# A change to a kernel

A Trainium2 kernel in Tile. Each change is traced through the code before it is run; then its result is given, and at the end why.

## The reference

~~~python
import numpy as np
import jax
import jax.numpy as jnp
def _softmax(x, axis=-1):
    return jax.nn.softmax(x, axis=axis)
def _gelu(x):
    return jax.nn.gelu(x, approximate=True)
def _silu(x):
    return jax.nn.silu(x)
def _sigmoid(x):
    return jax.nn.sigmoid(x)
def _layernorm(x, axis=-1, eps=1e-05):
    m = jnp.mean(x, axis=axis, keepdims=True)
    v = jnp.var(x, axis=axis, keepdims=True)
    return (x - m) / jnp.sqrt(v + eps)
def _scatter_add(tgt, idx, src, axis=0):
    return tgt.at[idx].add(src)
def _segment_sum(src, seg, n):
    return jax.ops.segment_sum(src, seg, n)
kernel_name = 'mk_flamingo_gated_d1_seqx_r4_e39b7e'
def setup_inputs(seed: int=0):
    np.random.seed(seed)
    _w = jnp.asarray
    def _rec_inputs():
        import jax
        import jax.numpy as jnp
        _rk = jax.random.key(seed)
        x = -0.000929 + 1 * jax.random.normal(jax.random.fold_in(_rk, 1), (8, 512, 256), jnp.float32)
        _lenS = 512 - jax.random.randint(jax.random.fold_in(_rk, 7), (8,), 0, max(1, 512 // 4) + 1, jnp.int32)
        _lenS2 = 1601 - jax.random.randint(jax.random.fold_in(_rk, 8), (8,), 0, max(1, 1601 // 4) + 1, jnp.int32)
        _ctx_1024P = jax.random.normal(jax.random.fold_in(_rk, 11), (8, 16, 256), jnp.float32)
        _ctx_1024c = jax.random.dirichlet(jax.random.fold_in(_rk, 511), 0.3 * jnp.ones((16,), jnp.float32), (8, 1601))
        _ctx_1024t = jnp.einsum('bsk,bkd->bsd', _ctx_1024c, _ctx_1024P)
        _ctx_1024t = _ctx_1024t * jax.lax.rsqrt(jnp.mean(jnp.square(_ctx_1024t)) + 1e-12) * 0.953939
        ctx_1024 = -1.52775e-05 + 0.999936 * (_ctx_1024t + 0.3 * jax.random.normal(jax.random.fold_in(_rk, 611), (8, 1601, 256), jnp.float32))
        _g = jax.random.normal(jax.random.fold_in(_rk, 9001), (2, 1), jnp.float32)
        _g = jnp.sign(_g) * jnp.maximum(jnp.abs(_g), 1.0) + (_g == 0) * 1.0
        g_xattn = _g[0]
        g_ffn = _g[1]
        return (x, ctx_1024, g_xattn, g_ffn)
    x, ctx_1024, g_xattn, g_ffn = _rec_inputs()
    def _L0_xattn_setup():
        import jax, jax.numpy as jnp
        import numpy as np
        B, N, L, D, H = (8, 128, 1024, 256, 16)
        key = jax.random.key(seed)
        ks = jax.random.split(key, 7)
        s = 1.0 / np.sqrt(D)
        return {'q': jax.random.normal(ks[0], (B, N, D), dtype=jnp.float32), 'k': jax.random.normal(ks[1], (B, L, D), dtype=jnp.float32), 'v': jax.random.normal(ks[2], (B, L, D), dtype=jnp.float32), 'Wq': jax.random.normal(ks[3], (D, D), dtype=jnp.float32) * s, 'Wk': jax.random.normal(ks[4], (D, D), dtype=jnp.float32) * s, 'Wv': jax.random.normal(ks[5], (D, D), dtype=jnp.float32) * s, 'Wo': jax.random.normal(ks[6], (D, D), dtype=jnp.float32) * s}
    _L0_xattn_all = _L0_xattn_setup()
    _L0_xattn_in = {k: v for k, v in _L0_xattn_all.items() if k in ('Wq', 'Wk', 'Wv', 'Wo')}
    del _L0_xattn_all
    def _L0_ffn_setup():
        import jax, jax.numpy as jnp
        import numpy as np
        N_EXPERTS = 8
        TOP_K = 2
        key = jax.random.key(seed)
        k1, k2, k3, k4 = jax.random.split(key, 4)
        B, T, C, H, E = (2, 512, 256, 1024, N_EXPERTS)
        x = jax.random.normal(k1, (B, T, C), dtype=jnp.float32)
        router_w = jax.random.normal(k2, (E, C), dtype=jnp.float32) * 0.02
        w1 = jax.random.normal(k3, (E, C, H), dtype=jnp.float32) * (1.0 / np.sqrt(C))
        w2 = jax.random.normal(k4, (E, H, C), dtype=jnp.float32) * (1.0 / np.sqrt(H))
        return {'x': x, 'router_w': router_w, 'w1': w1, 'w2': w2}
    _L0_ffn_all = _L0_ffn_setup()
    _L0_ffn_in = {k: v for k, v in _L0_ffn_all.items() if k in ('router_w', 'w1', 'w2')}
    del _L0_ffn_all
    return {'x': x, 'ctx_1024': ctx_1024, 'g_xattn': g_xattn, 'g_ffn': g_ffn, 'L0_xattn_Wq': _L0_xattn_in['Wq'], 'L0_xattn_Wk': _L0_xattn_in['Wk'], 'L0_xattn_Wv': _L0_xattn_in['Wv'], 'L0_xattn_Wo': _L0_xattn_in['Wo'], 'L0_ffn_router_w': _L0_ffn_in['router_w'], 'L0_ffn_w1': _L0_ffn_in['w1'], 'L0_ffn_w2': _L0_ffn_in['w2']}
def reference(x, ctx_1024, g_xattn, g_ffn, L0_xattn_Wq, L0_xattn_Wk, L0_xattn_Wv, L0_xattn_Wo, L0_ffn_router_w, L0_ffn_w1, L0_ffn_w2):
    import jax
    import jax.numpy as jnp
    def _L0_xattn_ref(q, k, v, Wq, Wk, Wv, Wo):
        import jax, jax.numpy as jnp
        import numpy as np
        B, N, L, D, H = (8, 128, 1024, 256, 16)
        Bq, Nq, Dm = q.shape
        Lk = k.shape[1]
        Hh = H
        Dh = Dm // Hh
        scale = Dm ** (-0.5)
        qh = (q @ Wq.T).reshape(Bq, Nq, Hh, Dh).transpose(0, 2, 1, 3)
        kh = (k @ Wk.T).reshape(Bq, Lk, Hh, Dh).transpose(0, 2, 1, 3)
        vh = (v @ Wv.T).reshape(Bq, Lk, Hh, Dh).transpose(0, 2, 1, 3)
        attn = jnp.einsum('bhnc,bhlc->bhnl', qh * scale, kh)
        attn = jax.nn.softmax(attn, axis=2)
        attn = attn / jnp.sum(attn, axis=-1, keepdims=True)
        out = jnp.einsum('bhnl,bhlc->bhnc', attn, vh)
        out = out.transpose(0, 2, 1, 3).reshape(Bq, Nq, Dm)
        return out @ Wo.T
    def _L0_ffn_ref(x, router_w, w1, w2):
        import jax, jax.numpy as jnp
        import numpy as np
        N_EXPERTS = 8
        TOP_K = 2
        B, T, C = x.shape
        E = N_EXPERTS
        xf = x.reshape(-1, C)
        logits = jnp.einsum('nc,ec->ne', xf, router_w)
        probs = jax.nn.softmax(logits, axis=-1)
        top_w, top_i = jax.lax.top_k(probs, TOP_K)
        top_w = top_w / jnp.sum(top_w, axis=-1, keepdims=True)
        comb = jnp.einsum('nk,nke->ne', top_w, jax.nn.one_hot(top_i, E, dtype=xf.dtype))
        h = jax.nn.gelu(jnp.einsum('nc,ech->enh', xf, w1), approximate=False)
        y = jnp.einsum('enh,ehc->enc', h, w2)
        out = jnp.einsum('ne,enc->nc', comb, y)
        return out.reshape(B, T, C)
    x = x + jnp.tanh(g_xattn[0]) * _L0_xattn_ref(_layernorm(x, axis=-1), ctx_1024, ctx_1024, L0_xattn_Wq, L0_xattn_Wk, L0_xattn_Wv, L0_xattn_Wo)
    x = x + jnp.tanh(g_ffn[0]) * _L0_ffn_ref(_layernorm(x, axis=-1), L0_ffn_router_w, L0_ffn_w1, L0_ffn_w2)
    return x
_drawn_inputs = setup_inputs
def setup_inputs(seed=0):
    import zlib
    import numpy as np
    out = dict(_drawn_inputs(seed))
    spreads = {}
    factors = {}
    for name, (base, spread) in spreads.items():
        noise = np.random.default_rng([zlib.crc32(name.encode()), seed]).standard_normal(out[name].shape)
        drawn = base * np.exp(spread * noise) if base else spread * noise
        out[name] = jnp.asarray(drawn.astype(out[name].dtype))
    for name, factor in factors.items():
        out[name] = (out[name] * factor).astype(out[name].dtype)
    return out
~~~

## The kernel

This version passes the check below.

~~~python
from contextlib import ExitStack
import concourse.bass as bass
import concourse.tile as tile
from concourse import mybir
from concourse._compat import with_exitstack
F32 = mybir.dt.float32
F32R = mybir.dt.float32r
I32 = mybir.dt.int32
U32 = mybir.dt.uint32
AF = mybir.ActivationFunctionType
ALU = mybir.AluOpType
AX = mybir.AxisListType
PS = bass.MemoryType.PSUM
DR = bass.MemoryType.DRAM
N, D, L, H, DH = 512, 256, 1601, 16, 16
E, HID = 8, 1024
NLT = 13
LP = 1602
CH = [(0, 384), (384, 384), (768, 384), (1152, 450)]
AHEAD = 3
BLK = 256
EPS = 1e-5
class Ordered:
    def __init__(self, tc, eng):
        self._tc, self._eng, self._last = tc, eng, None
    def pin(self):
        new, kind = [], self._eng.engine
        for i in reversed(self._tc.nc.cur_bb.bb.instructions):
            if i.engine == kind:
                if i.name == self._last:
                    break
                new.append(i)
            if len(new) > 24:
                break
        dep = mybir.DependencyInfo(mybir.DependencyClass.NoSync, mybir.DependencyReason.DATA)
        for i in reversed(new):
            if self._last is not None:
                self._tc.add_manual_dep(i, self._last, dep, reason="program order")
            self._last = i.name
    def __getattr__(self, name):
        f = getattr(self._eng, name)
        def g(*a, **k):
            r = f(*a, **k)
            self.pin()
            return r
        return g
@with_exitstack
def gated_xattn_moe(ctx: ExitStack, tc, x, ctxT, g1, g2, wqT, wkT, wvT, woT, rwT, w1, w2, cmat, crow, out):
    nc = tc.nc
    pe, ve, ac, po, sp = (Ordered(tc, e) for e in (nc.tensor, nc.vector, nc.scalar, nc.gpsimd, nc.sync))
    B = x.shape[0]
    T = B * N
    CAP = T
    NROW = E * CAP + BLK
    NBLK = (2 * T + E * (BLK - 1)) // BLK
    xnt = nc.dram_tensor("xn_table", (T + 128, D), F32).ap()
    lst = nc.dram_tensor("slot_list", (NROW, 2), I32).ap()
    const = ctx.enter_context(tc.tile_pool(name="const", bufs=1))
    actx = ExitStack()
    w = actx.enter_context(tc.tile_pool(name="w", bufs=1))
    dpool = actx.enter_context(tc.tile_pool(name="dscr", bufs=2, space=DR))
    cpool = actx.enter_context(tc.tile_pool(name="ctx", bufs=2))
    kstp = actx.enter_context(tc.tile_pool(name="kst", bufs=2))
    ktp = actx.enter_context(tc.tile_pool(name="kt", bufs=4))
    xp = actx.enter_context(tc.tile_pool(name="xp", bufs=1))
    sm = actx.enter_context(tc.tile_pool(name="sm", bufs=4))
    ep = actx.enter_context(tc.tile_pool(name="ep", bufs=3))
    sps = actx.enter_context(tc.tile_pool(name="sps", bufs=3, space=PS))
    avp = actx.enter_context(tc.tile_pool(name="avp", bufs=1, space=PS))
    mps = actx.enter_context(tc.tile_pool(name="mps", bufs=1, space=PS))
    XT, CT = {}, {}
    def load_x(b):
        xt = xp.tile([128, 4, D], F32, name=f"x{b}", tag="x")
        sp.dma_start(out=xt, in_=x[b].rearrange("(t p) d -> p t d", p=128))
        XT[b] = xt
    def load_ct(b, c):
        o, n = CH[c]
        ct = cpool.tile([128, 2, 450], F32, name=f"ct{b}_{c}", tag="ct")
        sp.dma_start(out=ct[:, :, 0:n], in_=ctxT[b].rearrange("(k p) l -> p k l", p=128)[:, :, o:o + n])
        CT[b, c] = ct
    ws = {}
    def load_w(nm, src, tmp=None):
        t = xp.tile([128, 2, D], F32, name="w" + nm, tag=tmp) if tmp else w.tile([128, 2, D], F32, name="w" + nm)
        sp.dma_start(out=t, in_=src.rearrange("(k p) f -> p k f", p=128))
        ws[nm] = t
    load_ct(0, 0)
    load_w("k", wkT, "an")
    load_w("v", wvT, "xnT2")
    load_ct(0, 1)
    load_x(0)
    ident = const.tile([128, 128], F32, name="ident")
    sp.dma_start(out=ident, in_=cmat[0])
    load_w("q", wqT)
    upper = const.tile([128, 128], F32, name="upper")
    sp.dma_start(out=upper, in_=cmat[1])
    rows = const.tile([128, 3, 64], F32, name="rows")
    sp.dma_start(out=rows, in_=crow)
    tg = const.tile([128, 2], F32, name="tg")
    sp.dma_start(out=tg[:, 0:1], in_=g1.rearrange("(a b) -> a b", a=1).to_broadcast([128, 1]))
    sp.dma_start(out=tg[:, 1:2], in_=g2.rearrange("(a b) -> a b", a=1).to_broadcast([128, 1]))
    load_w("o", woT)
    rw = w.tile([128, 2, E], F32, name="rw")
    sp.dma_start(out=rw, in_=rwT.rearrange("(k p) e -> p k e", p=128))
    iota8 = rows[:, 0, 0:E]
    ebase = rows[:, 1, 0:E]
    iotab = rows[:, 2, 0:NBLK]
    pidf = rows[:, 0, 63:64]
    mhalf = const.tile([128, 4], F32, name="mhalf")
    po.memset(mhalf, -0.5)
    ones = const.tile([128, 128], F32, name="ones")
    cum = const.tile([128, E], F32, name="cum")
    NV = 3
    qzs, vxs, vps = [], [], []
    for i in range(4):
        t = w.tile([128, 4, N], F32R, name=f"qz{i}")
        qzs.append(t)
    for i in range(2):
        t = w.tile([128, NLT, H, DH + 1], F32, name=f"vx{i}")
        vxs.append(t)
    for i in range(NV):
        t = w.tile([128, 4, 32], F32, name=f"vp{i}")
        vps.append(t)
    def zero_q(i):
        ve.memset(qzs[i].rearrange("p a n -> p (a n)").bitcast(F32), 0.0)
    def setup_rest():
        blank = xp.tile([128, 4, D], F32, name="blank", tag="an")
        z = blank[:, 3, :]
        po.memset(z, 0.0)
        li = blank.rearrange("p a d -> p (a d)")[:, 0:NROW // 64].bitcast(I32).rearrange("p (a c) -> p a c", c=2)
        ve.memset(li.rearrange("p a c -> p (a c)"), 0)
        ve.tensor_scalar(li[:, :, 0], li[:, :, 0], pidf, float(T), ALU.add, ALU.add)
        sp.dma_start(out=lst.rearrange("(a p) c -> p a c", p=128), in_=li)
        sp.dma_start(out=xnt[T:T + 128, :], in_=z)
        sp.dma_start(out=out[T:T + 128, :], in_=z)
    def misc(name):
        t = mps.tile([128, 512], F32, name=name, tag="misc")
        return t
    def ln_stats(src, nm):
        st = sm.tile([128, 4, 6], F32, name="st" + nm, tag="st", bufs=2)
        mv = sm.tile([128, 4, 2], F32, name="mv" + nm, tag="mv", bufs=2)
        for t in range(4):
            ve.bn_stats(st[:, t, :], src[:, t, :])
            if t:
                ve.bn_aggr(mv[:, t - 1, :], st[:, t - 1, :])
            yield "ev", 0.4
        ve.bn_aggr(mv[:, 3, :], st[:, 3, :])
        return mv
    def ln_apply(mv, src, dst, nm, gap=1):
        rs = sm.tile([128, 4], F32, name="rs" + nm, tag="rs", bufs=2)
        ng = sm.tile([128, 4], F32, name="nm" + nm, tag="nmn", bufs=2)
        po.tensor_scalar(rs, mv[:, :, 1], EPS, None, ALU.add)
        po.tensor_scalar(ng, mv[:, :, 0], -1.0, None, ALU.mult)
        yield "wait", gap
        po.tensor_tensor(rs, rs, mhalf, ALU.pow)
        for t in range(4):
            yield "wait", gap
            po.tensor_scalar(dst[:, t, :], src[:, t, :], ng[:, t:t + 1], rs[:, t:t + 1], ALU.add, ALU.mult)
        yield "wait", gap
    def transposed(src, dst, nm):
        for k in range(2):
            yield "pe", 0.5
            ps = misc(f"{nm}_{k}")
            for t in range(4):
                pe.transpose(ps[:, 128 * t:128 * t + 128], src[:, t, 128 * k:128 * k + 128], ident)
            yield "ev", 0.6
            ve.tensor_copy(dst[:, k, :], ps)
    class Lane:
        def __init__(self):
            self.q, self.req, self.ready, self.at = [], None, 0, -1
    posts, preps, back = Lane(), Lane(), Lane()
    lock = [None]
    def advance(lane):
        while lane.q:
            try:
                lane.req = next(lane.q[0])
                return
            except StopIteration:
                lane.q.pop(0)
                lane.req = None
    def add(lane, g):
        lane.q.append(g)
        if lane.req is None:
            advance(lane)
    evac_at = [-1]
    dve = [0.0]
    def fill(slot, pe_left, ev_rate):
        dve[0] = min(dve[0] + ev_rate, 0.6)
        moved = True
        while moved:
            moved = False
            for lane in ([lock[0], back] if lock[0] else [posts, preps, back]):
                if lane.req is None or lane.ready > slot:
                    continue
                kind, c = lane.req
                if kind == "wait":
                    lane.ready = slot + c
                    advance(lane)
                    moved = True
                    break
                if kind == "until":
                    if not c():
                        continue
                    advance(lane)
                    moved = True
                    break
                if kind == "pe" and pe_left >= c and evac_at[0] < slot:
                    pe_left -= c
                    advance(lane)
                    lane.at = slot
                    lock[0] = lane
                    moved = True
                    break
                if kind in ("ev", "ea") and (kind == "ea" or dve[0] > 0) and lane.at < slot:
                    if kind == "ev":
                        dve[0] -= c
                    advance(lane)
                    if lock[0] is lane:
                        lock[0] = None
                        evac_at[0] = slot
                    moved = True
                    break
    open_splits = [0]
    def split_store(src, dst, n, dram):
        po.tensor_scalar(dst[:, 0, 0:n], src[:, 0:n], 1.0, 0.0, ALU.mult, ALU.add)
        yield "wait", 1
        po.tensor_tensor(dst[:, 1, 0:n], src[:, 0:n], dst[:, 0, 0:n].bitcast(F32), ALU.subtract)
        open_splits[0] -= 1
        yield "wait", 2
        sp.dma_start(out=dram, in_=dst[:, :, 0:n].bitcast(F32))
    def stage(b, nm, ps, n, scale, dram):
        if b == 0:
            qs = kstp.tile([128, 2, N], F32R, name="s" + nm, tag="kst")
            if scale == 1.0:
                ac.copy(qs[:, 0, 0:n], ps[:, 0:n])
                ve.tensor_tensor(qs[:, 1, 0:n], ps[:, 0:n], qs[:, 0, 0:n].bitcast(F32), ALU.subtract)
            else:
                ac.activation(qs[:, 0, 0:n], ps[:, 0:n], AF.Copy, scale=scale)
                ve.scalar_tensor_tensor(qs[:, 1, 0:n], ps[:, 0:n], scale, qs[:, 0, 0:n].bitcast(F32), ALU.mult, ALU.subtract)
            sp.dma_start(out=dram, in_=qs[:, :, 0:n].bitcast(F32))
        else:
            qr = kstp.tile([128, N], F32, name="r" + nm, tag="kraw")
            ac.activation(qr[:, 0:n], ps[:, 0:n], AF.Copy, scale=scale)
            qs = kstp.tile([128, 2, N], F32R, name="s" + nm, tag="kst")
            open_splits[0] += 1
            add(back, split_store(qr, qs, n, dram))
    def split_ct(b, c, gap):
        n = CH[c][1]
        ct = CT.pop((b, c))
        cs = cpool.tile([128, 2, 2, 450], F32R, name=f"cs{b}_{c}", tag="cs")
        if not gap:
            ac.copy(cs[:, 0, :, 0:n], ct[:, :, 0:n])
            ve.tensor_tensor(cs[:, 1, :, 0:n], ct[:, :, 0:n], cs[:, 0, :, 0:n].bitcast(F32), ALU.subtract)
        else:
            for k in range(2):
                yield "wait", gap
                po.tensor_scalar(cs[:, 0, k, 0:n], ct[:, k, 0:n], 1.0, 0.0, ALU.mult, ALU.add)
                yield "wait", gap
                po.tensor_tensor(cs[:, 1, k, 0:n], ct[:, k, 0:n], cs[:, 0, k, 0:n].bitcast(F32), ALU.subtract)
        yield "wait", gap
        CS[b, c] = cs
    CS = {}
    KD, QD = {}, {}
    def prep_q(b):
        xt = XT[b]
        yield "ev", 0.4
        mv = yield from ln_stats(xt, f"a{b}")
        yield from ln_apply(mv, xt, xt, f"a{b}", 1 if b else 0)
        xnT = xp.tile([128, 2, N], F32, name=f"xnT{b}", tag="xnT")
        yield from transposed(xt, xnT, f"tp{b}")
        qd = dpool.tile([2, D, N], F32, name=f"qd{b}", tag="qd")
        for m in range(2):
            yield "pe", 0.9
            ps = misc(f"qp{b}_{m}")
            for k in range(2):
                if k:
                    yield "pe", 0.9
                pe.matmul(ps, ws["q"][:, k, 128 * m:128 * m + 128], xnT[:, k, :], start=k == 0, stop=k == 1)
            yield "until", lambda: open_splits[0] < 2
            yield "ea", 0.5
            stage(b, f"q{b}_{m}", ps, N, -1.0 / 16.0, qd[:, 128 * m:128 * m + 128, :].rearrange("a p n -> p a n"))
        QD[b] = qd
    TERMS = ((0, 0), (0, 1), (1, 0))
    def prep_kv(b):
        kds = []
        for m in range(2):
            kd = dpool.tile([2, 128, L], F32, name=f"kd{b}_{m}", tag=f"kd{m}")
            kds.append(kd)
        vx = vxs[b % 2]
        for c, (o, n) in enumerate(CH):
            if b == 0:
                if c + 1 < len(CH) and (b, c + 1) not in CT:
                    load_ct(b, c + 1)
                drain(split_ct(b, c, 0))
            yield "until", lambda: (b, c) in CS
            cs = CS.pop((b, c))
            if b > 0 and c + 1 < len(CH):
                if c + 2 < len(CH):
                    load_ct(b, c + 2)
                add(back, split_ct(b, c + 1, 1))
            for m in range(2):
                yield "pe", 0.95
                ps = misc(f"kp{b}_{c}_{m}")
                i = 0
                for k in range(2):
                    for a, d in TERMS:
                        pe.matmul(ps[:, 0:n], ws["ks"][:, a, k, 128 * m:128 * m + 128], cs[:, d, k, 0:n], start=i == 0, stop=i == 5)
                        i += 1
                yield "until", lambda: open_splits[0] < 2
                yield "ea", 0.4
                w_ = min(n, L - o)
                stage(b, f"k{b}_{c}_{m}", ps, w_, 1.0, kds[m][:, :, o:o + w_].rearrange("a p l -> p a l"))
            lts = list(range(o // 128, (o + n - 2) // 128 + 1))
            for g in range(0, len(lts), 2):
                sub = lts[g:g + 2]
                ps = None
                for u, lt in enumerate(sub):
                    lo, r = 128 * lt - o, min(128, L - 128 * lt)
                    yield "pe", 0.7
                    if ps is None:
                        ps = misc(f"vq{b}_{lt}")
                    i = 0
                    for k in range(2):
                        for a, d in TERMS:
                            pe.matmul(ps[0:r, 256 * u:256 * u + 256], cs[:, d, k, lo:lo + r], ws["vs"][:, a, k, :], start=i == 0, stop=i == 5)
                            i += 1
                rs = [min(128, L - 128 * lt) for lt in sub]
                if len(set(rs)) == 1:
                    groups = [(0, sub[0], len(sub), rs[0])]
                else:
                    groups = [(u, lt, 1, rs[u]) for u, lt in enumerate(sub)]
                yield "ev", 0.6
                for u, lt, q, r in groups:
                    ve.tensor_copy(vx[0:r, lt:lt + q, :, 0:DH], ps[0:r, 256 * u:256 * (u + q)].rearrange("p (s h d) -> p s h d", s=q, d=DH))
        KD[b, 0], KD[b, 1] = kds
    def prep(b):
        if (b, 0) not in CT:
            load_x(b)
            load_ct(b, 0)
            load_ct(b, 1)
            yield "wait", 12
        add(back, split_ct(b, 0, 1))
        yield from prep_q(b)
        if b + 1 < B:
            load_x(b + 1)
        yield from prep_kv(b)
        if b + 1 < B:
            load_ct(b + 1, 0)
            load_ct(b + 1, 1)
    KT = {}
    def load_heads(b, hg):
        kt = ktp.tile([128, 2, L], F32R, name=f"kt{b}_{hg}", tag="kt")
        qz = qzs[hg]
        kd, qd = KD[b, hg // 2], QD[b]
        f0 = 64 * (hg % 2)
        for par in range(2):
            for r in range(4):
                p0 = 64 * par + 16 * r
                s = kd[r // 2, f0:f0 + 64, :].rearrange("(p a d) l -> a d p l", p=2, a=2)[par]
                sp.dma_start(out=kt[p0:p0 + 16, :, :].bitcast(F32), in_=s)
                s = qd[r % 2, 64 * hg:64 * hg + 64, :].rearrange("(p a d) n -> a d p n", p=2, a=2)[par]
                sp.dma_start(out=qz[p0:p0 + 16].rearrange("q (p a) n -> q a p n", a=2)[:, par].bitcast(F32), in_=s)
        KT[b, hg] = kt
    AN = {}
    open_av = [0]
    scattered = [False]
    def save_av(b, hg, a):
        avs = sm.tile([128, N], F32, name=f"avs{b}_{hg}", tag="avs", bufs=1)
        ac.copy(avs, a)
        open_av[0] += 1
        return post_hg(b, hg, avs)
    def post_hg(b, hg, avs):
        yield "wait", 1
        if hg == 0:
            an = xp.tile([128, 4, D], F32, name=f"an{b}", tag="an")
            AN[b] = an
        yield "pe", 0.5
        ps = misc(f"avt{b}_{hg}")
        for t in range(4):
            pe.transpose(ps[:, 128 * t:128 * t + 128], avs[:, 128 * t:128 * t + 128], ident)
        open_av[0] -= 1
        v = ps.rearrange("p (t j c) -> p t j c", t=4, j=4)
        yield "ev", 0.6
        rd = sm.tile([128, 4, 4], F32, name=f"rd{b}_{hg}", tag="rd", bufs=2)
        ve.reciprocal(rd, v[:, :, :, DH])
        ve.tensor_tensor(AN[b][:, :, 64 * hg:64 * hg + 64].rearrange("p t (j d) -> p t j d", d=DH), v[:, :, :, 0:DH],
                         rd.unsqueeze(3).to_broadcast([128, 4, 4, DH]), ALU.mult)
        if hg == 3:
            yield "wait", 1
            yield from post(b)
    def post(b):
        an = AN[b]
        x1 = xp.tile([128, 4, D], F32, name=f"x1{b}", tag="x1")
        sp.dma_start(out=x1, in_=x[b].rearrange("(t p) d -> p t d", p=128))
        anT = xp.tile([128, 2, N], F32, name=f"anT{b}", tag="xnT2")
        yield from transposed(an, anT, f"at{b}")
        yield "wait", 1
        for g in range(2):
            ps = None
            for i in range(2):
                t = 2 * g + i
                yield "pe", 0.9
                if ps is None:
                    ps = misc(f"op{b}_{g}")
                for k in range(2):
                    pe.matmul(ps[:, 256 * i:256 * i + 256], anT[:, k, 128 * t:128 * t + 128], ws["o"][:, k, :], start=k == 0, stop=k == 1)
            yield "ev", 0.6
            ve.scalar_tensor_tensor(x1[:, 2 * g:2 * g + 2, :].rearrange("p a d -> p (a d)"), ps, tg[:, 0:1],
                                    x1[:, 2 * g:2 * g + 2, :].rearrange("p a d -> p (a d)"), ALU.mult, ALU.add)
        yield "ev", 0.4
        mv = yield from ln_stats(x1, f"f{b}")
        sp.dma_start(out=out[N * b:N * b + N, :].rearrange("(t p) d -> p t d", p=128), in_=x1)
        xn = xp.tile([128, 4, D], F32, name=f"xm{b}", tag="an")
        yield from ln_apply(mv, x1, xn, f"f{b}")
        sp.dma_start(out=xnt[N * b:N * b + N, :].rearrange("(t p) d -> p t d", p=128), in_=xn)
        xnT = xp.tile([128, 2, N], F32, name=f"xmT{b}", tag="xnT2")
        yield from transposed(xn, xnT, f"xt{b}")
        yield "wait", 1
        yield "pe", 0.9
        ps = misc(f"lg{b}")
        for t in range(4):
            for k in range(2):
                pe.matmul(ps[:, E * t:E * t + E], xnT[:, k, 128 * t:128 * t + 128], rw[:, k, :], start=k == 0, stop=k == 1)
        yield "ev", 0.1
        lg = sm.tile([128, 4, E], F32, name=f"lgs{b}", tag="lg", bufs=1)
        ve.tensor_copy(lg.rearrange("p t e -> p (t e)"), ps[:, 0:4 * E])
        yield "ev", 0.6
        mx = sm.tile([128, 4, 8], F32, name=f"mx{b}", tag="mx", bufs=1)
        ix = sm.tile([128, 4, 8], U32, name=f"ix{b}", tag="ix", bufs=1)
        for t in range(4):
            ve.max(mx[:, t, :], lg[:, t, :])
            ve.max_index(ix[:, t, :], mx[:, t, :], lg[:, t, :])
        ee = sm.tile([128, 4], F32, name=f"ee{b}", tag="ee", bufs=2)
        po.tensor_tensor(ee, mx[:, :, 1], mx[:, :, 0], ALU.subtract)
        yield "ev", 0.4
        ixf = sm.tile([128, 2, 4], F32, name=f"ixf{b}", tag="ixf", bufs=2)
        ve.tensor_copy(ixf, ix[:, :, 0:2].rearrange("p t k -> p k t"))
        oh = sm.tile([128, 2, 4, E], F32, name=f"oh{b}", tag="oh", bufs=1)
        for k in range(2):
            ve.tensor_tensor(oh[:, k], iota8.unsqueeze(1).to_broadcast([128, 4, E]),
                             ixf[:, k, :].unsqueeze(2).to_broadcast([128, 4, E]), ALU.is_equal)
        ac.activation(ee, ee, AF.Exp)
        wt = sm.tile([128, 2, 4], F32, name=f"wt{b}", tag="wt", bufs=2)
        po.tensor_scalar(wt[:, 0, :], ee, 1.0, None, ALU.add)
        ms = sm.tile([128, 4, E], F32, name=f"ms{b}", tag="ms", bufs=1)
        po.tensor_tensor(ms, oh[:, 0], oh[:, 1], ALU.add)
        cs = sm.tile([128, 4, E], F32, name=f"cs{b}", tag="cs", bufs=1)
        for t in range(4):
            po.tensor_copy(cs[:, t, :], cum)
            po.tensor_tensor(cum, cum, ms[:, t, :], ALU.add)
        yield "wait", 2
        yield "pe", 0.9
        ps = misc(f"rk{b}")
        for t in range(4):
            pe.matmul(ps[:, E * t:E * t + E], upper, ms[:, t, :], start=True, stop=False)
            pe.matmul(ps[:, E * t:E * t + E], ones, cs[:, t, :], start=False, stop=True)
        yield "ev", 0.3
        rk = sm.tile([128, 4, E], F32, name=f"rks{b}", tag="rk", bufs=1)
        ve.tensor_tensor(rk, ps[:, 0:4 * E].rearrange("p (t e) -> p t e", e=E), ebase.unsqueeze(1).to_broadcast([128, 4, E]), ALU.add)
        ve.reciprocal(wt[:, 0, :], wt[:, 0, :])
        for k in range(2):
            po.tensor_tensor(oh[:, k], oh[:, k], rk, ALU.mult)
        yield "wait", 1
        yield "ev", 0.3
        df = sm.tile([128, 2, 4], F32, name=f"df{b}", tag="df", bufs=2)
        ve.tensor_reduce(df, oh, AX.X, ALU.add)
        di = sm.tile([128, 8], I32, name=f"di{b}", tag="di", bufs=2)
        ve.tensor_copy(di, df.rearrange("p k t -> p (k t)"))
        po.tensor_tensor(wt[:, 1, :], ee, wt[:, 0, :], ALU.mult)
        en = sm.tile([128, 8, 2], I32, name=f"en{b}", tag="en", bufs=2)
        po.tensor_scalar(en[:, :, 1].bitcast(F32), wt.rearrange("p k t -> p (k t)"), tg[:, 1:2], None, ALU.mult)
        for t in range(4):
            po.tensor_scalar(en[:, t::4, 0], pidf.to_broadcast([128, 2]), float(N * b + 128 * t), None, ALU.add)
        for i in range(8):
            yield "wait", 2
            sc = po.indirect_dma_start(out=lst, out_offset=bass.IndirectOffsetOnAxis(di[:, i:i + 1], 0),
                                       in_=en[:, i, :], in_offset=None, bounds_check=NROW - 1, oob_is_err=False)
            if scattered[0]:
                tc.declare_no_dep(sc.ins, group="slots", reason="every row of the list is written by one scatter")
            tc.add_to_no_dep_group("slots", sc.ins)
            scattered[0] = True
    def drain(g):
        for _ in g:
            pass
    for nm in ("k", "v"):
        t = w.tile([128, 2, 2, D], F32R, name=f"w{nm}s")
        ac.copy(t[:, 0], ws[nm])
        ve.tensor_tensor(t[:, 1], ws[nm], t[:, 0].bitcast(F32), ALU.subtract)
        ws[nm + "s"] = t
    for t in vps:
        po.memset(t.rearrange("p a n -> p (a n)"), 0.0)
    for t in vxs:
        po.memset(t[:, :, :, DH], 1.0)
    po.memset(cum, 0.0)
    po.memset(ones, 1.0)
    ac.activation(tg, tg, AF.Tanh)
    zero_q(0)
    drain(prep_q(0))
    zero_q(1)
    drain(prep_kv(0))
    load_heads(0, 0)
    load_heads(0, 1)
    zero_q(2)
    zero_q(3)
    load_heads(0, 2)
    load_heads(0, 3)
    setup_rest()
    its = [(b, hg, lt) for b in range(B) for hg in range(4) for lt in range(NLT)]
    NP = 2 * len(its)
    S, ET, RC, NM = {}, {}, {}, {}
    av = [None]
    todo = [(b, hg) for b in range(1, B) for hg in range(4)]
    s_done = set()
    def rows_of(lt):
        return min(128, L - 128 * lt)
    def emit_s(p):
        if p >= NP:
            return
        b, hg, lt = its[p // 2]
        pr = p % 2
        r = rows_of(lt)
        s = sps.tile([128, 2, N], F32, name=f"s{p}", tag="s")
        S[p] = s
        for h in range(2):
            pe.matmul(s[0:r, h, :], KT[b, hg][:, pr, 128 * lt:128 * lt + r], qzs[hg][:, 2 * pr + h, :], start=True, stop=True)
        if lt == NLT - 1 and pr == 1:
            s_done.add((b, hg))
    def emit_max(p):
        if p >= NP:
            return
        r = rows_of(its[p // 2][2])
        nm = sm.tile([128, 2], F32, name=f"nm{p}", tag="nm")
        ve.tensor_reduce(nm[0:r], S[p][0:r], AX.X, ALU.min)
        NM[p] = nm
    def emit_av(it):
        b, hg, lt = its[it]
        r = rows_of(lt)
        if lt == 0:
            a = avp.tile([128, N], F32, name=f"av{it}", tag="av")
            av[0] = a
        e = ET.pop(it)
        for j in range(4):
            pe.matmul(av[0][32 * j:32 * j + 32, :], vps[it % NV][0:r, j, :], e[0:r, j, :], start=lt == 0, stop=lt == NLT - 1)
    for p in range(AHEAD):
        emit_s(p)
    emit_max(0)
    emit_max(1)
    ended = None
    for p in range(NP):
        if p % 104 == 104 - AHEAD - 8 and p + 104 < NP:
            q = p
            if preps.req: print("FORCE", p, posts.req, preps.req, len(preps.q))
            while preps.req or back.req:
                fill(q, 9.0, 9.0)
                q += 1
        it, pr = p // 2, p % 2
        b, hg, lt = its[it]
        r = rows_of(lt)
        emit_max(p + 2)
        if pr == 0:
            e = ep.tile([128, 4, N], F32, name=f"e{it}", tag="e")
            ET[it] = e
            rc = sm.tile([128, 4], F32, name=f"rc{it}", tag="rc")
            RC[it] = rc
        s, nm = S.pop(p), NM.pop(p)
        rc = RC[it]
        for h in range(2):
            j = 2 * pr + h
            ac.activation(ET[it][0:r, j, :], s[0:r, h, :], AF.Exp, bias=nm[0:r, h:h + 1], scale=-1.0, accum_out=rc[0:r, j:j + 1])
        if pr == 1:
            ve.reciprocal(rc[0:r], rc[0:r])
            po.tensor_tensor(vps[it % NV][0:r, :, 0:DH + 1], vxs[b % 2][0:r, lt, 4 * hg:4 * hg + 4, :],
                             rc[0:r].unsqueeze(2).to_broadcast([r, 4, DH + 1]), ALU.mult)
        if ended is not None:
            q = p
            while open_av[0]:
                fill(q, 9.0, 9.0)
                q += 1
            add(posts, save_av(*ended))
            ended = None
        emit_s(p + AHEAD)
        if pr == 0 and it > 0:
            emit_av(it - 1)
            if lt == 0:
                ended = (*its[it - 1][:2], av[0])
        if hg == 0 and lt == 1 and pr == 0 and b + 1 < B:
            add(preps, prep(b + 1))
        fill(p, 0.95 if pr == 1 else 0.0, 0.22)
        while todo:
            b2, h2 = todo[0]
            if (b2 > 0 and (b2 - 1, h2) not in s_done) or (b2, h2 // 2) not in KD or b2 not in QD:
                break
            todo.pop(0)
            print("load", p, b2, h2)
            load_heads(b2, h2)
    emit_av(len(its) - 1)
    add(posts, save_av(*its[-1][:2], av[0]))
    p = NP
    while posts.req or preps.req or back.req:
        fill(p, 9.0, 9.0)
        p += 1
    actx.close()
    fctx = ExitStack()
    fc = fctx.enter_context(tc.tile_pool(name="fc", bufs=1))
    wp = fctx.enter_context(tc.tile_pool(name="fw", bufs=2))
    fp = fctx.enter_context(tc.tile_pool(name="fp", bufs=2))
    tps = fctx.enter_context(tc.tile_pool(name="tps", bufs=2, space=PS))
    hps = fctx.enter_context(tc.tile_pool(name="hps", bufs=3, space=PS))
    yps = fctx.enter_context(tc.tile_pool(name="yps", bufs=2, space=PS))
    ps = tps.tile([128, 512], F32, name="cnt", tag="t")
    pe.matmul(ps[:, 0:E], ones, cum, start=True, stop=True)
    ci = fc.tile([128, E], I32, name="ci")
    ve.tensor_scalar(ci, ps[:, 0:E], float(BLK - 1), None, ALU.add)
    ve.tensor_scalar(ci, ci, 8, None, ALU.arith_shift_right)
    nb = fc.tile([128, E], F32, name="nb")
    ve.tensor_copy(nb, ci)
    cb = fc.tile([128, E], F32, name="cb")
    ve.tensor_copy(cb[:, 0:1], nb[:, 0:1])
    for e in range(1, E):
        ve.tensor_tensor(cb[:, e:e + 1], cb[:, e - 1:e], nb[:, e:e + 1], ALU.add)
    be = fc.tile([128, NBLK], F32, name="be")
    bs = fc.tile([128, NBLK], F32, name="bs")
    tmp = fc.tile([128, NBLK], F32, name="tmp")
    ve.memset(be, 0.0)
    ve.memset(bs, 0.0)
    for e in range(E):
        ve.tensor_scalar(tmp, iotab, cb[:, e:e + 1], None, ALU.is_ge)
        ve.tensor_tensor(be, be, tmp, ALU.add)
        ve.scalar_tensor_tensor(bs, tmp, nb[:, e:e + 1], bs, ALU.mult, ALU.add)
    ve.tensor_tensor(bs, iotab, bs, ALU.subtract)
    ve.tensor_scalar(bs, bs, float(BLK), None, ALU.mult)
    ve.scalar_tensor_tensor(bs, be, float(CAP), bs, ALU.mult, ALU.add)
    bi = fc.tile([128, 2, NBLK], I32, name="bi")
    ve.tensor_scalar(bi[:, 0, :], bs, float(E * CAP), None, ALU.min)
    ve.tensor_scalar(bi[:, 1, :], be, float(E - 1), None, ALU.min)
    IDS, XR, XS, WA, WB, WAS, WBS, HS = {}, {}, {}, {}, {}, {}, {}, {}
    def reg(j, i, top):
        v = nc.sync.value_load(bi[0:1, j, i:i + 1], min_val=0, max_val=top)
        sp.pin()
        return v
    def load_ids(i):
        if i < NBLK:
            t = fp.tile([128, 2, 2], I32, name=f"ids{i}", tag="ids", bufs=6)
            sp.dma_start(out=t, in_=lst[bass.DynSlice(reg(0, i, E * CAP), BLK), :].rearrange("(s p) c -> p s c", p=128))
            IDS[i] = t
    def load_wa(i):
        if i < NBLK:
            t = wp.tile([128, 2, HID], F32, name=f"wa{i}", tag="wa")
            sp.dma_start(out=t, in_=w1[bass.DynSlice(reg(1, i, E - 1), 1), :, :].rearrange("o (k p) h -> p (o k) h", p=128))
            WA[i] = t
    def load_wb(i):
        if i < NBLK:
            t = wp.tile([128, 8, D], F32, name=f"wb{i}", tag="wb")
            sp.dma_start(out=t, in_=w2[bass.DynSlice(reg(1, i, E - 1), 1), :, :].rearrange("o (k p) h -> p (o k) h", p=128))
            WB[i] = t
    def gather(i):
        if i < NBLK:
            t = fp.tile([128, 2, D], F32, name=f"xr{i}", tag="xr", bufs=3)
            for s in range(2):
                po.indirect_dma_start(out=t[:, s, :], out_offset=None, in_=xnt, in_offset=bass.IndirectOffsetOnAxis(IDS[i][:, s, 0:1], 0),
                                      bounds_check=T + 127, oob_is_err=False)
            XR[i] = t
    def split_w(raw, out_, i, j, nm):
        if i >= NBLK:
            return
        if j == 0:
            t = wp.tile([128, 2, 2048], F32R, name=f"{nm}{i}", tag=nm)
            out_[i] = t
        src = raw[i].rearrange("p a b -> p (a b)")[:, 512 * j:512 * j + 512]
        dst = out_[i][:, :, 512 * j:512 * j + 512]
        ac.copy(dst[:, 0, :], src)
        ve.tensor_tensor(dst[:, 1, :], src, dst[:, 0, :].bitcast(F32), ALU.subtract)
        if j == 3:
            del raw[i]
    def xpose(i):
        if i >= NBLK:
            return
        xr = XR.pop(i)
        ps = tps.tile([128, 512], F32, name=f"xps{i}", tag="t")
        for k in range(2):
            for s in range(2):
                pe.transpose(ps[:, 256 * k + 128 * s:256 * k + 128 * s + 128], xr[:, s, 128 * k:128 * k + 128], ident)
        xs = fp.tile([128, 2, 2, BLK], F32R, name=f"xs{i}", tag="xs")
        ac.copy(xs[:, 0].rearrange("p k n -> p (k n)"), ps)
        ve.tensor_tensor(xs[:, 1].rearrange("p k n -> p (k n)"), ps, xs[:, 0].rearrange("p k n -> p (k n)").bitcast(F32), ALU.subtract)
        XS[i] = xs
    def gemm1(i, g):
        if i >= NBLK:
            return
        if g == 0:
            t = fp.tile([128, 2, 8, BLK], F32R, name=f"hs{i}", tag="hs")
            HS[i] = t
        xs, wa, hs = XS[i], WAS[i].rearrange("p a (k h) -> p a k h", k=2), HS[i]
        ps = hps.tile([128, 2, BLK], F32, name=f"hp{i}_{g}", tag="h")
        for u in range(2):
            m = 2 * g + u
            n = 0
            for k in range(2):
                for a, c in TERMS:
                    pe.matmul(ps[:, u, :], wa[:, a, k, 128 * m:128 * m + 128], xs[:, c, k, :], start=n == 0, stop=n == 5)
                    n += 1
        gl = fp.tile([128, 2, BLK], F32, name=f"gl{i}_{g}", tag="gl", bufs=3)
        ac.activation(gl, ps, AF.Gelu)
        ac.copy(hs[:, 0, 2 * g:2 * g + 2, :], gl)
        ve.tensor_tensor(hs[:, 1, 2 * g:2 * g + 2, :], gl, hs[:, 0, 2 * g:2 * g + 2, :].bitcast(F32), ALU.subtract)
        if g == 3:
            del XS[i], WAS[i]
    def gemm2(i, s):
        hs, wb = HS[i], WBS[i].rearrange("p a (k c) -> p a k c", k=8)
        ps = yps.tile([128, D], F32, name=f"yp{i}_{s}", tag="y")
        n = 0
        for k in range(8):
            for a, c in TERMS:
                pe.matmul(ps, hs[:, a, k, 128 * s:128 * s + 128], wb[:, c, k, :], start=n == 0, stop=n == 23)
                n += 1
        return ps
    def put(i, s, ps):
        ids = IDS[i]
        ys = fp.tile([128, D], F32, name=f"ys{i}_{s}", tag="ys", bufs=4)
        ve.tensor_scalar(ys, ps, ids[:, s, 1:2].bitcast(F32), None, ALU.mult)
        po.indirect_dma_start(out=out, out_offset=bass.IndirectOffsetOnAxis(ids[:, s, 0:1], 0), in_=ys, in_offset=None,
                              bounds_check=T + 127, oob_is_err=True, compute_op=ALU.add)
    for i in range(4):
        load_ids(i)
        if i < 3:
            load_wa(i) if i < 2 else None
        if i < 2:
            load_wb(i)
    for i in range(3):
        gather(i)
    for j in range(4):
        split_w(WA, WAS, 0, j, "was")
    load_wa(2)
    xpose(0)
    for g in range(4):
        gemm1(0, g)
        split_w(WA, WAS, 1, g, "was")
    xpose(1)
    for j in range(4):
        split_w(WB, WBS, 0, j, "wbs")
    for i in range(NBLK):
        load_ids(i + 4)
        load_wa(i + 3)
        load_wb(i + 2)
        gather(i + 3)
        for g in range(4):
            gemm1(i + 1, g)
            split_w(WA, WAS, i + 2, g, "was")
        xpose(i + 2)
        p0 = gemm2(i, 0)
        for j in range(3):
            split_w(WB, WBS, i + 1, j, "wbs")
        put(i, 0, p0)
        p1 = gemm2(i, 1)
        split_w(WB, WBS, i + 1, 3, "wbs")
        put(i, 1, p1)
        del HS[i], WBS[i]
    fctx.close()
_INS = ["x", "ctx_1024", "g_xattn", "g_ffn", "L0_xattn_Wq", "L0_xattn_Wk", "L0_xattn_Wv", "L0_xattn_Wo", "L0_ffn_router_w", "L0_ffn_w1", "L0_ffn_w2"]
def _layout(inputs):
    import numpy as np
    c = np.ascontiguousarray
    B = inputs["x"].shape[0]
    a = {
        "x": c(inputs["x"]),
        "ctxT": c(np.pad(np.transpose(inputs["ctx_1024"], (0, 2, 1)), ((0, 0), (0, 0), (0, LP - L)))),
        "g1": c(inputs["g_xattn"]),
        "g2": c(inputs["g_ffn"]),
        "wqT": c(np.transpose(inputs["L0_xattn_Wq"])),
        "wkT": c(np.transpose(inputs["L0_xattn_Wk"])),
        "wvT": c(np.transpose(inputs["L0_xattn_Wv"])),
        "woT": c(np.transpose(inputs["L0_xattn_Wo"])),
        "rwT": c(np.transpose(inputs["L0_ffn_router_w"])),
        "w1": c(inputs["L0_ffn_w1"]),
        "w2": c(inputs["L0_ffn_w2"]),
    }
    cm = np.zeros((2, 128, 128), np.float32)
    cm[0] = np.eye(128)
    cm[1] = np.triu(np.ones((128, 128)), 1)
    cr = np.zeros((128, 3, 64), np.float32)
    cr[:, 0, 0:E] = np.arange(E)
    cr[:, 0, 63] = np.arange(128)
    cr[:, 1, 0:E] = np.arange(E) * (B * N)
    cr[:, 2, :] = np.arange(64)
    a["cmat"], a["crow"] = cm, cr
    return a
def kernel(**inputs):
    import numpy as np
    import concourse.bacc as bacc
    from concourse.bass_utils import run_bass_kernel_spmd
    arrays = _layout({k: np.asarray(inputs[k]) for k in _INS})
    B = arrays["x"].shape[0]
    nc = bacc.Bacc("TRN2", target_bir_lowering=False, num_devices=1)
    args = [nc.dram_tensor(k, a.shape, mybir.dt.from_np(a.dtype), kind="ExternalInput").ap() for k, a in arrays.items()]
    o = nc.dram_tensor("out", (B * N + 128, D), F32, kind="ExternalOutput").ap()
    with tile.TileContext(nc) as tc:
        gated_xattn_moe(tc, *args, o)
    r = run_bass_kernel_spmd(nc, [arrays], core_ids=[0])
    return r.results[0]["out"][:B * N].reshape(B, N, D)
~~~

## The check

Each version is built for the chip and then run in the instruction-level simulator with its race detector on. The run must end, and the outputs must be finite and agree with the reference within bounds. A version can fail by a data race, a semaphore race, a deadlock, NaN or inf, wrong values, a read of memory that it has not written, or a refusal by the build. The simulator fills memory that was never written with NaN and refuses most reads of bytes that still belong to an earlier tile. Tile gives a tile its slot at its first write; tiles of one tag take their slots in the order in which the code first writes them, while other ready work may be reordered; a deadlock over slots is found when the kernel is built.

## Change 1, to the kernel above

~~~diff
--- before.py
+++ after.py
@@ -167,7 +167,7 @@
     class Lane:
         def __init__(self):
             self.q, self.req, self.ready, self.at = [], None, 0, -1
-    posts, preps, back = Lane(), Lane(), Lane()
+    posts, preps, quer, back = Lane(), Lane(), Lane(), Lane()
     lock = [None]
     def advance(lane):
         while lane.q:
@@ -188,7 +188,7 @@
         moved = True
         while moved:
             moved = False
-            for lane in ([lock[0], back] if lock[0] else [posts, preps, back]):
+            for lane in ([lock[0], back] if lock[0] else [posts, preps, quer, back]):
                 if lane.req is None or lane.ready > slot:
                     continue
                 kind, c = lane.req
@@ -220,13 +220,15 @@
                     moved = True
                     break
     open_splits = [0]
-    def split_store(src, dst, n, dram):
+    unstored = {}
+    def split_store(key, src, dst, n, dram):
         po.tensor_scalar(dst[:, 0, 0:n], src[:, 0:n], 1.0, 0.0, ALU.mult, ALU.add)
         yield "wait", 1
         po.tensor_tensor(dst[:, 1, 0:n], src[:, 0:n], dst[:, 0, 0:n].bitcast(F32), ALU.subtract)
         open_splits[0] -= 1
         yield "wait", 2
         sp.dma_start(out=dram, in_=dst[:, :, 0:n].bitcast(F32))
+        unstored[key] -= 1
     def stage(b, nm, ps, n, scale, dram):
         if b == 0:
             qs = kstp.tile([128, 2, N], F32R, name="s" + nm, tag="kst")
@@ -242,7 +244,8 @@
             ac.activation(qr[:, 0:n], ps[:, 0:n], AF.Copy, scale=scale)
             qs = kstp.tile([128, 2, N], F32R, name="s" + nm, tag="kst")
             open_splits[0] += 1
-            add(back, split_store(qr, qs, n, dram))
+            unstored[nm[0], b] = unstored.get((nm[0], b), 0) + 1
+            add(back, split_store((nm[0], b), qr, qs, n, dram))
     def split_ct(b, c, gap):
         n = CH[c][1]
         ct = CT.pop((b, c))
@@ -333,19 +336,15 @@
                     ve.tensor_copy(vx[0:r, lt:lt + q, :, 0:DH], ps[0:r, 256 * u:256 * (u + q)].rearrange("p (s h d) -> p s h d", s=q, d=DH))
         KD[b, 0], KD[b, 1] = kds
     def prep(b):
-        if (b, 0) not in CT:
-            load_x(b)
-            load_ct(b, 0)
-            load_ct(b, 1)
-            yield "wait", 12
         add(back, split_ct(b, 0, 1))
-        yield from prep_q(b)
-        if b + 1 < B:
-            load_x(b + 1)
         yield from prep_kv(b)
         if b + 1 < B:
             load_ct(b + 1, 0)
             load_ct(b + 1, 1)
+    def prep_x(b):
+        yield from prep_q(b)
+        if b + 1 < B:
+            load_x(b + 1)
     KT = {}
     def load_heads(b, hg):
         kt = ktp.tile([128, 2, L], F32R, name=f"kt{b}_{hg}", tag="kt")
@@ -504,6 +503,10 @@
     load_heads(0, 2)
     load_heads(0, 3)
     setup_rest()
+    if B > 1:
+        load_ct(1, 0)
+        load_ct(1, 1)
+        load_x(1)
     its = [(b, hg, lt) for b in range(B) for hg in range(4) for lt in range(NLT)]
     NP = 2 * len(its)
     S, ET, RC, NM = {}, {}, {}, {}
@@ -548,8 +551,8 @@
     for p in range(NP):
         if p % 104 == 104 - AHEAD - 8 and p + 104 < NP:
             q = p
-            if preps.req: print("FORCE", p, posts.req, preps.req, len(preps.q))
-            while preps.req or back.req:
+            if preps.req or quer.req: print("FORCE", p, posts.req, preps.req, len(preps.q))
+            while preps.req or quer.req or back.req:
                 fill(q, 9.0, 9.0)
                 q += 1
         it, pr = p // 2, p % 2
@@ -584,10 +587,11 @@
                 ended = (*its[it - 1][:2], av[0])
         if hg == 0 and lt == 1 and pr == 0 and b + 1 < B:
             add(preps, prep(b + 1))
-        fill(p, 0.95 if pr == 1 else 0.0, 0.22)
+            add(quer, prep_x(b + 1))
+        fill(p, 0.95 if pr == 1 else 0.0, 0.30)
         while todo:
             b2, h2 = todo[0]
-            if (b2 > 0 and (b2 - 1, h2) not in s_done) or (b2, h2 // 2) not in KD or b2 not in QD:
+            if (b2 > 0 and (b2 - 1, h2) not in s_done) or (b2, h2 // 2) not in KD or b2 not in QD or unstored.get(("k", b2)) or unstored.get(("q", b2)):
                 break
             todo.pop(0)
             print("load", p, b2, h2)
@@ -595,7 +599,7 @@
     emit_av(len(its) - 1)
     add(posts, save_av(*its[-1][:2], av[0]))
     p = NP
-    while posts.req or preps.req or back.req:
+    while posts.req or preps.req or quer.req or back.req:
         fill(p, 9.0, 9.0)
         p += 1
     actx.close()
~~~

### Trace

1. The hunks in order.
 - A fourth lane, `quer`, is created.
 - It joins the unlocked scan list in `fill`.
 - `split_store` gains `key` and lowers `unstored[key]` after its store.
 - `stage` raises that count for b > 0.
 - `prep` loses its loads, its wait and `prep_q`; `prep_x` holds `prep_q` and the next `load_x`.
 - `load_ct(1, 0)`, `load_ct(1, 1)` and `load_x(1)` move in front of the main loop.
 - The force loop and the final loop also drain `quer`.
 - `prep_x(b + 1)` is queued beside `prep(b + 1)`, and the VectorE rate goes from 0.22 to 0.30.
 - The `todo` test reads `unstored`.
 No tile, tag, shape or bank is added. Tags whose use is reordered include misc, kst, kraw, ct, cs, x, xnT, st, mv, rs and nmn.

2. Do the moved loads write before their readers, under the right names? `prep(1)` is queued at p = 2 (hg 0, lt 1, pr 0) and starts at once: `add(back, split_ct(1, 0, 1))` executes `CT.pop((1, 0))`. `load_ct(1, 0)` stands before the loop. In `prep_kv(1)`, c = 0 loads (1, 2) and queues the split of (1, 1), present; c = 1 loads (1, 3) and queues (1, 2); c = 2 queues (1, 3). The end loads (2, 0) and (2, 1), which batch 2 pops. For x, `load_x(1)` precedes `prep_x(1)`, and each `prep_x(b)` ends with `load_x(b + 1)`. At b = 7, `b + 1 < B` stops both. Every name is written first.

3. Slots for those loads. Tag ct has two. By the time of `load_ct(1, 0)` all four batch 0 chunks are split, because `drain(prep_kv(0))` ran. `load_ct(b, 2)` comes after `(b, 0) in CS`, which is set after the last GpSimd split op has been emitted, so the freed slot depends only on earlier instructions. Tag x has one slot: `load_x(1)` needs the transposes of x0, emitted in `prep_q(0)`; later calls come after `transposed` in the same generator. No slot cycle is found here.

4. Can `prep_q` and `prep_kv` hold the single misc bank at once? A "pe" request sets `lock[0] = lane`, and the scan list becomes `[lock[0], back]` until that lane's "ev" or "ea". In `prep_q(1)`, m = 0: the first pe takes the lock, `misc("qp1_0")` is written, the k = 1 pe keeps it, then the "until", then "ea" runs `stage`, which emits `ac.activation(qr..., ps...)` before the lock clears. `prep_kv` has the same form: pe, six matmuls, until, ea, stage; and pe, pe, ev, copies for V. In the "ev"/"ea" branch `advance(lane)` emits the reader before `lock[0] = None`. `prep_q`'s unlocked "ev" requests for the statistics touch no misc tile. The next misc tile is therefore first written after the former one's last reader was emitted; the lock covers the third lane too.

5. Can the locked "until" stall for ever? It asks `open_splits[0] < 2`. The count falls in `split_store`, on `back`, which stays in the list. `back` yields only "wait" requests, including any `split_ct` ahead in the queue, so its head always advances. `prep_kv`'s other "until", `(b, c) in CS`, is met with no lock held, and `back` supplies it as well.

6. kraw and kst have two slots each, now shared by interleaved q and k stages. Between a satisfied "until" and its "ea" no other lane can stage, since the lock is held. With counts 0, 1, 2, a third stage is held until one split has emitted both GpSimd reads of its kraw tile; so a third kraw write waits on emitted readers. The third kst tile is first written inside `split_store` on the FIFO `back`, after the first one's `sp.dma_start` was emitted. That order holds for q and k mixed.

7. Can `load_heads` be emitted before a store, now that q may finish last? Take q last: `QD[b] = qd` is set in the same advance as the m = 1 stage, with its store still queued, so the old condition would open too soon. The new one tests `unstored.get(("q", b2))`. The stage name is `q1_0`, so `nm[0]` is "q" and the key is ("q", 1); for k, `k1_c_m` gives ("k", 1). Keys match. `unstored[...]` rises before `add(back, ...)`, and falls after the `sp.dma_start`. A momentary zero between two stages is harmless: QD is set only after the second q stage and KD only after all eight k stages and the V copies. Batch 0 never writes the dict, but its loads are direct and its stores are emitted in `stage`. The data dependence of loads on stores is then recorded by the DRAM tiles qd and kd; batch b−1's loads are all emitted by p = 100 of batch b−2.

8. Is the force point early enough? A batch has 104 passes; the force runs at p % 104 = 93. The first scores of the next batch are emitted at p = 101 through `emit_s(p + 3)`. The loop runs until preps, quer and back are empty, so every `unstored` count is 0, and the `todo` loop of pass 93 loads heads 0 to 2. Head 3 needs `(b, 3) in s_done`, set by `emit_s(103)` at p = 100, and loads in that same pass. Termination: rate 9.0 caps dve at 0.6, above zero; pe 9.0 covers 0.95; q rises so `evac_at`, `at` and `ready` pass; a lock held by posts clears because posts is then scanned. The loop ends.

9. Other interleavings. V copies into `vxs[(b+1) % 2]` now start sooner, but only after p = 2 of batch b, when every GpSimd read of batch b−1's V is emitted; these are ordinary tracked tiles. st, mv, rs and nmn have two slots: posts holds at most one set and quer one, as preps did; `prep_kv` takes none. xnT has one slot, written only by `prep_q`, once per batch. `post` runs in one FIFO, so an, x1, xnT2 and avs see no new overlap. The rate 0.30 changes emission spacing, not order inside a generator.

10. Names and operands. `quer` and `unstored` are defined before any call that reads them; the one caller of `split_store` passes five arguments. No new instruction form appears, so no new operand rule applies. Arithmetic per batch is unchanged, including start and stop flags inside each misc group, which the lock keeps together; thus the PSUM rule about one group's first matmul clearing another's written bits, stated on the Trainium skill's PSUM page, is not provoked.

11. Weighing. No fault was met. The riskiest access is the q and k DRAM read in `load_heads` when q finishes after k; the line `unstored.get(("k", b2)) or unstored.get(("q", b2))` closes it, with the decrement placed after the store. Next riskiest is the single misc bank under three lanes, closed by the lock. The forecast is a pass, with remaining doubt about slot order under the new interleaving.

Verdict before the run: it passes the check (chance of passing: 90 in 100).

### Result

The version passed the check.

## Why change 1 passed

A near version produced NaN or inf:

~~~text
NonfiniteError: qd2_3266 has 16384 nan elements, 100%
~~~

From that version to this one:

~~~diff
--- before.py
+++ after.py
@@ -221,5 +221,6 @@
                     break
     open_splits = [0]
-    def split_store(src, dst, n, dram):
+    unstored = {}
+    def split_store(key, src, dst, n, dram):
         po.tensor_scalar(dst[:, 0, 0:n], src[:, 0:n], 1.0, 0.0, ALU.mult, ALU.add)
         yield "wait", 1
@@ -228,4 +229,5 @@
         yield "wait", 2
         sp.dma_start(out=dram, in_=dst[:, :, 0:n].bitcast(F32))
+        unstored[key] -= 1
     def stage(b, nm, ps, n, scale, dram):
         if b == 0:
@@ -243,5 +245,6 @@
             qs = kstp.tile([128, 2, N], F32R, name="s" + nm, tag="kst")
             open_splits[0] += 1
-            add(back, split_store(qr, qs, n, dram))
+            unstored[nm[0], b] = unstored.get((nm[0], b), 0) + 1
+            add(back, split_store((nm[0], b), qr, qs, n, dram))
     def split_ct(b, c, gap):
         n = CH[c][1]
@@ -589,5 +592,5 @@
         while todo:
             b2, h2 = todo[0]
-            if (b2 > 0 and (b2 - 1, h2) not in s_done) or (b2, h2 // 2) not in KD or b2 not in QD:
+            if (b2 > 0 and (b2 - 1, h2) not in s_done) or (b2, h2 // 2) not in KD or b2 not in QD or unstored.get(("k", b2)) or unstored.get(("q", b2)):
                 break
             todo.pop(0)
~~~

The easiest place to break is `load_heads`, which reads the DRAM tiles `qd` and `kd`. `QD[b] = qd` runs in the same advance as the last q stage. For b > 0 that stage only queues `split_store` on `back`, and the store is emitted some slots later.

The starting kernel ran `yield from prep_q(b)` ahead of `prep_kv(b)`. The q stores were thus far ahead of `KD`, and the FIFO `back` lane put them before the k stores. With q in its own lane `quer`, q may finish last.

The near version has the split lanes but tests only `s_done`, `KD` and `QD`. Its message, `qd2_3266 has 16384 nan elements, 100%`, fits one `load_heads` q read: 16 × 2 × 512 = 16384 elements. The lines that differ change what is emitted only through the `todo` test, and `load_heads` is the only reader of `qd`. So a load of batch 2 was emitted before the store of those rows, and Tile saw no earlier write to order it behind. The read must be emitted after the write; the NaN elements in the message show the breach.

Here `unstored` rises in `stage`, falls after `sp.dma_start(out=dram, ...)`, and the `todo` loop breaks while either count is nonzero. The misc bank under three lanes is kept by `lock[0]`, and `open_splits[0] < 2` bounds kraw.

On a chip. No chip run of this version is shown, and a pass in the simulator leaves that open.

The trace in hindsight. The forecast was right. Step 7 decided it: it saw that `QD[b] = qd` is set while the m = 1 store is still queued, that "the old condition would open too soon", and that the keys ("q", b) and ("k", b) match. The near run bears this out for q on batch 2; which q load failed first is not printed, and an early k load is not run separately.

The recount agrees: 104 passes per batch, force at 104 − 3 − 8 = 93, `emit_s(103)` at p = 100, eight k stages per batch. The closing doubt about slot order under the new interleaving is settled for this build and simulator run only. No step rested on left-out lines.

To carry over. When a generator that produces data in DRAM is moved to its own lane, check that the consumer's gate waits until the store itself has been emitted, not only until the tile has been published in a dictionary.
